# A change to a kernel

A Trainium2 kernel in raw Bass. Each change is traced through the code before it is run; then its result is given, and at the end why.

## The inputs

From the reference program:

~~~python
kernel_name = 'mk_adj_ffn_d1_adj_r2_58db5b'
~~~

The reference program's inputs, by name, type and shape:

~~~text
x: float32 [16, 512, 256]
adj: float32 [16, 512, 512]
L0_gnn_W1: float32 [512, 256]
L0_gnn_b1: float32 [512]
L0_gnn_gamma: float32 [512]
L0_gnn_beta: float32 [512]
L0_gnn_W2: float32 [256, 512]
L0_gnn_b2: float32 [256]
L0_ffn_router_w: float32 [256, 4]
L0_ffn_router_b: float32 [4]
L0_ffn_expert_w: float32 [4, 256, 256]
L0_ffn_expert_b: float32 [4, 256]
L0_ffn_out_w: float32 [256, 256]
L0_ffn_out_b: float32 [256]
L0_ffn_norm_w: float32 [256]
~~~

## The kernel

This version passes the check below. Parts that the changes do not touch are left out, as marked.

~~~python
from contextlib import ExitStack
import concourse.bass as bass
from concourse import mybir
ALU = mybir.AluOpType
ACT = mybir.ActivationFunctionType
F32 = mybir.dt.float32
F16 = mybir.dt.float16
BF16 = mybir.dt.bfloat16
I32 = mybir.dt.int32
X = mybir.AxisListType.X
P = 128
EPS_LN = 1e-5
EPS_RMS = 1e-6
XS = 2.0 ** 11
# ... lines 15 to 18 left out
def build(nc, x, adj, adjt, wrow, w1t, b1, gamma, beta, w2t, b2, rw, rb, ew, eb, ow, ob, nw, out):
    N, C, D = x.shape[0], adj.shape[1], x.shape[3]
    DH = w1t.shape[1]
    NE = ew.shape[1]
    CT, KD, KH = C // P, D // P, DH // P
    CG = 2
    assert (C, D, DH, NE) == (512, 256, 512, 4)
    with ExitStack() as ctx:
        def sb(name, shape, dt):
            return ctx.enter_context(nc.sbuf_tensor(name, shape, dt))
        def sem(name):
            return ctx.enter_context(nc.semaphore(name))
        bank = [ctx.enter_context(nc.psum_tensor(f"bank{i}", [P, 512], F32)) for i in range(8)]
        A1_BANK, D_BANK, A2_BANK, DEG_BANK = (0, 3), 2, (4, 1), 7
        DEG = slice(64, 64 + CT)
        A3_BANK, HNT_BANK, V_BANK, U_BANK, B3_BANK = (0, 3, 4, 1), (2, 0, 2, 0), (1, 2), (3, 4), (1, 2)
        XT_BANK, R_BANK, E_BANK, O_BANK = (5, 6), 7, (5, 6, 7, 5, 6, 7, 5, 6), (6, 7)
        MT_BANK, MB_BANK = 2, (3, 4, 3, 4)
# ... lines 37 to 44 left out
        ewh, ewl = sb("ewh", [P, KD, NE * D], F16), sb("ewl", [P, KD, NE * D], F16)
        owh, owl = sb("owh", [P, KD, D], F16), sb("owl", [P, KD, D], F16)
        rwh, rwl = sb("rwh", [P, KD, NE], F16), sb("rwl", [P, KD, NE], F16)
        gam, bet = sb("gam", [P, KH], F32), sb("bet", [P, KH], F32)
        b1b = sb("b1b", [P, DH], F32)
        nwb = sb("nwb", [P, D], F32)
        rbb = sb("rbb", [P, CT, NE], F32)
        ebcol = sb("ebcol", [P, NE * D // P], F32)
# ... lines 53 to 67 left out
        ksc = sb("ksc", [P, 8], F32)
        ident = sb("ident", [P, P], F32)
        ident16 = sb("ident16", [P, P], F16)
        one16 = sb("one16", [P, 1], F16)
        epsln, epsrms = sb("epsln", [P, CT], F32), sb("epsrms", [P, CT], F32)
        mhalf, mone = sb("mhalf", [P, CT], F32), sb("mone", [P, CT], F32)
        tri = sb("tri", [P, CT, NE, NE], F32)
        sel = sb("sel", [P, NE, P], F16)
# ... lines 76 to 78 left out
        xin = sb("xin", [P, CT, D], F32)
# ... lines 80 to 87 left out
        xn = sb("xn", [P, CT, D], F32)
        xsh, xsl = sb("xsh", [P, CT, D], F16), sb("xsl", [P, CT, D], F16)
        xb = sb("xb", [P, CT, D], F32)
        dmax, be = (sb(n, [P, CT], F32) for n in ("dmax", "be"))
# ... lines 92 to 103 left out
        x1 = sb("x1", [P, CT, D], F32)
# ... lines 105 to 107 left out
        x2 = sb("x2", [P, CT, D], F32)
        x2o = sb("x2o", [P, CT, D], F32)
        xth, xtl = sb("xth", [P, KD, C], F16), sb("xtl", [P, KD, C], F16)
        spare, spare_p = sb("spare", [P, 1], F32), sb("spare_p", [P, 1], F32)
        lg = sb("lg", [P, CT, NE], F32)
        ldf, tie, beat = (sb(n, [P, CT, NE, NE], F32) for n in ("ldf", "tie", "beat"))
        rank, lsel, arg, th, wt, mask = (sb(n, [P, CT, NE], F32) for n in ("rank", "lsel", "arg", "th", "wt", "mask"))
        lsum = sb("lsum", [P, CT], F32)
        silu = sb("silu", [P, 4, 512], F32)
        m16 = sb("m16", [P, CT, P], F16)
        mt16 = sb("mt16", [P, C], F16)
        comb = sb("comb", [P, KD, C], F32)
        cth, ctl = sb("cth", [P, KD, C], F16), sb("ctl", [P, KD, C], F16)
        y = sb("y", [P, CT, D], F32)
        ysq = sb("ysq", [P, D], F32)
        yms, yme, yrr = (sb(n, [P, CT], F32) for n in ("yms", "yme", "yrr"))
        yf = sb("yf", [P, CT, D], F32)
# ... lines 125 to 128 left out
        table_set, a_abs, b_abs, c_abs, a_hi, b_hi, c_hi = (
            sem(n) for n in ("table_set", "a_abs", "b_abs", "c_abs", "a_hi", "b_hi", "c_hi"))
        own, a_mag, b_mag, c_mag = (sem(n) for n in ("own", "a_mag", "b_mag", "c_mag"))
        a_scale, b_scale, c_scale = (sem(n) for n in ("a_scale", "b_scale", "c_scale"))
        a_lo, b_lo, c_lo, vb_dn = (sem(n) for n in ("a_lo", "b_lo", "c_lo", "vb_dn"))
        bw_rdy = sem("bw_rdy")
        x_in, adj_in, adjt_in, x1_st, out_st = sem("x_in"), sem("adj_in"), sem("adjt_in"), sem("x1_st"), sem("out_st")
        deg_rdy, a3_rdy, hnt_rdy = sem("deg_rdy"), sem("a3_rdy"), sem("hnt_rdy")
        a1_rdy, a2_rdy, v_rdy, u_rdy, b3_rdy = (sem(n) for n in ("a1_rdy", "a2_rdy", "v_rdy", "u_rdy", "b3_rdy"))
        xt_rdy, o_rdy = sem("xt_rdy"), sem("o_rdy")
        d_rdy, lg_rdy, mt_rdy = sem("d_rdy"), sem("lg_rdy"), sem("mt_rdy")
        mb_rdy = sem("mb_rdy")
        e_rdy = sem("e_rdy")
        a1_hi, relu_dn, hn_dn, hnt_hi, u_hi, x2_dn, sq_dn, xn_dn = (
            sem(n) for n in ("a1_hi", "relu_dn", "hn_dn", "hnt_hi", "u_hi", "x2_dn", "sq_dn", "xn_dn"))
        a2_hi, v_hi, xt_hi, ct_hi = (sem(n) for n in ("a2_hi", "v_hi", "xt_hi", "ct_hi"))
        xs_hi, th_dn, mt_cp = sem("xs_hi"), sem("th_dn"), sem("mt_cp")
        silu_dn = sem("silu_dn")
        h_made, ht_made, xs_lo, xstat, lg_dn, arg_dn, mask_dn = (
            sem(n) for n in ("h_made", "ht_made", "xs_lo", "xstat", "lg_dn", "arg_dn", "mask_dn"))
        d_step = sem("d_step")
        r_step = sem("r_step")
        a1_lo, z_dn, hbn_dn, hstat, hnt_lo, u_lo, x1_dn, ybn_dn, xbn_dn, yf_dn = (
            sem(n) for n in ("a1_lo", "z_dn", "hbn_dn", "hstat", "hnt_lo", "u_lo", "x1_dn", "ybn_dn", "xbn_dn", "yf_dn"))
# ... lines 153 to 172 stand in the diff
            sp.dma_start(wf[:, :, :], wrow).then_inc(wrow_in, 16)
            sp.dma_start(xin[:, :, :], x[0]).then_inc(x_in, 16)
            for dst, src in ((bet[:, :], beta), (gam[:, :], gamma),
                             (w2f[:, :, :], w2t.rearrange("(k p) f -> p k f", p=P))):
                sp.dma_start(dst, src).then_inc(b_in, 16)
            sp.dma_start(adjin[:, :, :], adj[0].rearrange("(t p) e -> p t e", p=P)).then_inc(adj_in, 16)
            for dst, src in ((w1f[:, :, :], w1t.rearrange("(k p) h -> p k h", p=P)),
                             (b1b[:, :], b1.to_broadcast([P, DH]))):
                sp.dma_start(dst, src).then_inc(a_in, 16)
            sp.dma_start(adjtin[:, :, :], adjt[0].rearrange("(t p) c -> p t c", p=P)).then_inc(adjt_in, 16)
            for dst, src in (
                (ewf[:, :, :].rearrange("p k (e h) -> p k e h", e=NE), ew.rearrange("(k p) e h -> p k e h", p=P)),
                (owf[:, :, :], ow.rearrange("(k p) h -> p k h", p=P)),
                (rwf[:, :, :], rw.rearrange("(k p) e -> p k e", p=P)),
                (ebcol[:, :], eb),
                (nwb[:, :], nw.to_broadcast([P, D])), (rbb[:, 0, :], rb.to_broadcast([P, NE])),
            ):
                sp.dma_start(dst, src).then_inc(c_in, 16)
            def body(sp, g, conv, ffn, late, prep):
                if prep:
                    sp.wait_ge(xn_dn, 4 * g + 4)
                    sp.dma_start(xin[:, :, :], x[g + 1]).then_inc(x_in, 16)
                    sp.wait_ge(h_made, g + 1)
                    sp.dma_start(adjin[:, :, :], adj[g + 1].rearrange("(t p) e -> p t e", p=P)).then_inc(adj_in, 16)
                    sp.wait_ge(ht_made, g + 1)
                    sp.dma_start(adjtin[:, :, :], adjt[g + 1].rearrange("(t p) c -> p t c", p=P)).then_inc(adjt_in, 16)
                if ffn:
                    f = g - 1
                    sp.wait_ge(x1_dn, 4 * f + 4)
                    sp.dma_start(out[f], x1[:, :, :]).then_inc(x1_st, 16)
                if conv:
                    sp.wait_ge(xn_dn, 4 * g + 4)
                    sp.dma_start(xb[:, :, :], xn[:, :, :]).then_inc(xn_kept, 16)
                if conv and not ffn:
                    sp.wait_ge(vb_dn, 1)
                    for part in range(3):
                        sp.dma_start(vbias[32 * part:32 * part + 1, :], vbparts[:, part, :]).then_inc(vb_row, 16)
                if ffn:
# ... lines 211 to 218 stand in the diff
            nc.gpsimd.memset(epsln[:, :], EPS_LN).then_inc(tables, 1)
            nc.gpsimd.memset(mhalf[:, :], -0.5).then_inc(tables, 1)
            nc.gpsimd.memset(mone[:, :], -1.0).then_inc(tables, 1)
            nc.gpsimd.memset(ident16[:, :], 0.0).then_inc(tables, 1)
            nc.gpsimd.memset(ident[:, :], 0.0).then_inc(tables, 1)
            nc.gpsimd.memset(tri[:, :, :, :], 1.0).then_inc(tables, 1)
            nc.gpsimd.memset(epsrms[:, :], EPS_RMS).then_inc(tables, 1)
            nc.gpsimd.memset(mags[:, :], 0.0).then_inc(tables, 1)
            nc.gpsimd.memset(ones4[:, :], 1.0).then_inc(tables, 1)
            nc.gpsimd.memset(ones[:, :], 1.0).then_inc(tables, 1)
            nc.gpsimd.memset(sel[:, :, :], 0.0).then_inc(tables, 1)
            nc.gpsimd.memset(vbias[:, :], 0.0).then_inc(tables, 1)
            nc.gpsimd.memset(m16[:, :, :], 0.0).then_inc(tables, 1)
            nc.gpsimd.memset(one16[:, :], 1.0).then_inc(tables, 1)
            gp.wait_ge(tables, 14)
            for m in (ident16, ident):
                gp.affine_select(out=m[:, :], in_=m[:, :], compare_op=ALU.not_equal, fill=1.0, base=0,
                                 pattern=[[-1, P]], channel_multiplier=1).then_inc(tables, 1)
            gp.affine_select(out=tri[:, :, :, :], in_=tri[:, :, :, :], compare_op=ALU.is_gt, fill=0.0, base=0,
                             pattern=[[0, CT], [1, NE], [-1, NE]], channel_multiplier=0).then_inc(tables, 1)
            for i, part in enumerate((0, NE)):
                gp.wait_ge(tables, 17 + i)
                gp.affine_select(out=sel[:, :, :], in_=sel[:, :, :], compare_op=ALU.not_equal, fill=1.0, base=-part,
# ... lines 242 to 250 left out
            ALL = slice(0, CT)
            def split_w():
# ... lines 253 to 258 left out
                gp.wait_ge(wp_dn, 3)
                tt(wr2[:, :, :], wr1[:, :, :], wparts[:, :, :, 1], ALU.subtract).then_inc(wp_dn, 1)
                gp.wait_ge(wp_dn, 4)
                nc.gpsimd.tensor_copy(wparts[:, :, :, 2], wr2[:, :, :]).then_inc(wp_dn, 1)
                gp.wait_ge(wp_dn, 5)
            def prep_x(g, again=True):
                if again:
                    gp.wait_ge(d_rdy, g)
                root(xstat, xmv, xve, xrs, xnm, xnb, xrs_st, g, 4, 0, ALL, 1, 1)
                if not again:
                    split_w()
                nc.gpsimd.tensor_copy(wcur[:, :, :], wparts[:, g, :, :]).then_inc(w_cur, 1)
            def add_x(g):
                gp.wait_ge(xn_kept, 16 * g + 16)
                gp.dma_start(xb[:, :, :], x[g], accum_op=ALU.add).then_inc(xb_x, 16)
            def add_b2(g):
                gp.wait_ge(xb_x, 16 * g + 16)
                tt(spare_p[:, :], mone[:, 0:1], mone[:, 0:1], ALU.mult)
                gp.dma_start(xb[:, :, :], b2, accum_op=ALU.add).then_inc(xb_dn, 16)
            def add_x2(f):
                gp.wait_ge(x2_dn, 4 * f + 4)
# ... lines 280 to 296 stand in the diff
                    add_x2(f)
                if conv and ffn:
                    add_x(g)
                if conv:
                    for t in range(CT):
                        root(hstat, hmv, hve, hrs, hnm, hnb, hrs_st, g, 16, 4 * t, slice(t, t + 1), 4, t + 1)
                    if not ffn:
# ... lines 304 to 320 stand in the diff
            def prep_x(g, tiles, again=True):
                if tiles[0] == 0:
                    act.wait_ge(xrs_st, 4 * g + 4)
                    if again:
                        act.wait_ge(xn_kept, 16 * g)
                        act.wait_ge(xs_lo, g)
                for t in tiles:
                    af(xn[:, t, :], xin[:, t, :], ACT.Identity, bias=xnb[:, t:t + 1],
                       scale=xrs[:, t:t + 1]).then_inc(xn_dn, 1)
            def prep_x_hi(g, again=True):
                act.wait_ge(xn_dn, 4 * g + 4)
                if again:
                    act.wait_ge(a1_rdy, 2 * g)
                af(xsh[:, :, :], xn[:, :, :], ACT.Copy, scale=XS).then_inc(xs_hi, 1)
            act.wait_ge(tables, 1)
            af(ysq[:, 0:1], epsln[:, 0:1], ACT.Silu).then_inc(table_set, 1)
            def flat3(t):
                return t[:, :, :].rearrange("p k n -> p (k n)")
            def setup_abs_a():
                act.wait_ge(a_in, 32)
                af(absbuf[:, 0, :], flat3(w1f), ACT.Abs).then_inc(a_abs, 1)
# ... lines 342 to 363 left out
            def expert(act, f, i):
# ... lines 365 to 367 left out
                af(silu[:, i % 4, :], bank[E_BANK[i]][:, :], ACT.Silu, bias=ebcol[:, i:i + 1],
                   scale=ksc[:, 2:3]).then_inc(silu_dn, 1)
# ... lines 370 to 375 left out
            def norm_h(act, g, t):
                act.wait_ge(hrs_st, 16 * g + 4 * t + 4)
                af(hn[:, t, :], r[:, t, :], ACT.Identity, bias=hnb[:, t:t + 1],
                   scale=hrs[:, t:t + 1]).then_inc(hn_dn, 1)
# ... lines 380 to 390 left out
            def squares(act, f, j):
                act.wait_ge(y_dn, 2 * f + j + 1)
                for t in range(CG * j, CG * j + CG):
                    if t > 0:
                        act.wait_ge(sq_dn, 4 * f + t)
                    af(ysq[:, :], y[:, t, :], ACT.Square, scale=D ** -0.5, accum_out=yms[:, t:t + 1]).then_inc(sq_dn, 1)
# ... lines 397 to 402 left out
            def x2_part(act, f, j):
                act.wait_ge(yrs_st, 8 * f + 4 * j + 4)
                for t in range(CG * j, CG * j + CG):
                    af(x2[:, t, :], x1[:, t, :], ACT.Identity, bias=ynb[:, t:t + 1],
                       scale=yrs[:, t:t + 1]).then_inc(x2_dn, 1)
            def body(act, g, conv, ffn, late, prep):
# ... lines 409 to 494 left out
                if conv:
                    v_part(act, g, 1)
                if conv:
                    for e in range(CT):
                        if e % CG == 0:
                            act.wait_ge(u_rdy, 2 * g + e // CG + 1)
                        af(uh[:, e, :], bank[U_BANK[e // CG]][:, D * (e % CG):D * (e % CG) + D], ACT.Copy,
                           scale=be[:, e:e + 1]).then_inc(u_hi, 1)
                if conv and not ffn:
# ... lines 504 to 513 stand in the diff
            TT, TS, STT = v.tensor_tensor, v.tensor_scalar, v.scalar_tensor_tensor
            count = [0]
            def done(ins):
                count[0] += 1
# ... lines 518 to 524 stand in the diff
                    dve.wait_ge(u_rdy, 2 * g)
                TS(h16[:, :, :], adjin[:, :, :], 0.0, None, ALU.not_equal).then_inc(h_made, 1)
            def prep_ht(g):
                dve.wait_ge(adjt_in, 16 * g + 16)
                TS(ht16[:, :, :], adjtin[:, :, :], 0.0, None, ALU.not_equal).then_inc(ht_made, 1)
            def prep_x_stats(g):
                dve.wait_ge(x_in, 16 * g + 16)
                for t in range(CT):
                    v.bn_stats(xbn[:, t, :], xin[:, t, :]).then_inc(xbn_dn, 1)
            def prep_x_aggr(g, again=True):
# ... lines 535 to 538 left out
                for t in range(CT):
                    ins = v.bn_aggr(xmv[:, t, :], xbn[:, t, :])
                ins.then_inc(xstat, 1)
            def prep_x_lo(g):
                dve.wait_ge(xs_hi, g + 1)
                STT(xsl[:, :, :], xn[:, :, :], XS, xsh[:, :, :], ALU.mult, ALU.subtract).then_inc(xs_lo, 1)
# ... lines 545 to 586 left out
            def setup_bias(src, n, col, scale, parts, s_dn):
                done(TS(bval[:, 0:n], src[:, :], wsc[:, col:col + 1], scale, ALU.mult, ALU.mult))
                for part in range(3):
                    ins = v.tensor_copy(parts[:, part, :], bval[:, 0:n])
# ... lines 591 to 655 left out
            def y_part(f, j):
                dve.wait_ge(o_rdy, 2 * f + j + 1)
                if j == 0:
                    dve.wait_ge(x2o_dn, 16 * f + 16)
                s = slice(CG * j, CG * j + CG)
                STT(y[:, s, :], bank[O_BANK[j]][:, :].rearrange("p (t d) -> p t d", t=CG), ksc[:, 3:4], x2o[:, s, :],
                    ALU.mult, ALU.add).then_inc(y_dn, 1)
            def a1_part(g, j):
                dve.wait_ge(a1_hi, 4 * g + CG * j + CG)
                for e in range(CG * j, CG * j + CG):
                    STT(a1l[:, e, :], bank[A1_BANK[j]][:, D * (e % CG):D * (e % CG) + D], be[:, e:e + 1], a1h[:, e, :],
                        ALU.mult, ALU.subtract).then_inc(a1_lo, 1)
            def d_vector(g):
                dve.wait_ge(d_rdy, g + 1)
                v.reduce_sum(dsum[:, :], bank[D_BANK][:, 0:CT * 4].rearrange("p (t w) -> p t w", w=4)[:, :, 0:3],
                             X).then_inc(d_step, 1)
                dve.wait_ge(d_step, 6 * g + 1)
                TS(dclip[:, :], dsum[:, :], 1.2e-38, None, ALU.max).then_inc(d_step, 1)
                dve.wait_ge(d_step, 6 * g + 2)
                v.reciprocal(drec[:, :], dclip[:, :]).then_inc(d_step, 1)
                dve.wait_ge(d_step, 6 * g + 3)
                STT(dn[:, :], dsum[:, :], 0.0, drec[:, :], ALU.is_gt, ALU.mult).then_inc(d_step, 1)
                dve.wait_ge(d_step, 6 * g + 4)
                TS(dna[:, :], dn[:, :], ksc[:, 0:1], None, ALU.mult).then_inc(d_step, 1)
            def route(f):
                dve.wait_ge(lg_rdy, f + 1)
                STT(lg[:, :, :], bank[R_BANK][:, 0:CT * NE].rearrange("p (t e) -> p t e", e=NE), ksc[:, 4:5],
                    rbb[:, :, :], ALU.mult, ALU.add).then_inc(lg_dn, 1)
                dve.wait_ge(lg_dn, f + 1)
# ... lines 685 to 693 stand in the diff
                STT(lsel[:, :, :], rank[:, :, :], 1.5, lg[:, :, :], ALU.is_lt, ALU.mult).then_inc(r_step, 1)
                dve.wait_ge(r_step, 9 * f + 5)
                v.reduce_sum(lsum[:, :], lsel[:, :, :], X).then_inc(r_step, 1)
                dve.wait_ge(r_step, 9 * f + 6)
                STT(arg[:, :, :], lsum[:, :].unsqueeze(2).to_broadcast([P, CT, NE]), -0.5, lg[:, :, :],
                    ALU.mult, ALU.add).then_inc(arg_dn, 1)
            def make_mask(f):
                dve.wait_ge(th_dn, f + 1)
                TS(wt[:, :, :], th[:, :, :], 0.5, 0.5, ALU.mult, ALU.add).then_inc(r_step, 1)
                dve.wait_ge(r_step, 9 * f + 7)
                STT(mask[:, :, :], rank[:, :, :], 1.5, wt[:, :, :], ALU.is_lt, ALU.mult).then_inc(r_step, 1)
                dve.wait_ge(r_step, 9 * f + 8)
                v.tensor_copy(m16[:, :, 0:NE], mask[:, :, :]).then_inc(r_step, 1)
                dve.wait_ge(r_step, 9 * f + 9)
                TT(m16[:, :, NE:2 * NE], mask[:, :, :], m16[:, :, 0:NE], ALU.subtract).then_inc(mask_dn, 1)
            def finish(q, tiles, last, again):
                if again and tiles[0] == 0:
                    dve.wait_ge(out_st, 32 * q)
                for t in tiles:
                    dve.wait_ge(rr_st, 2 * q + (4 if last and t >= CG else 2))
                    STT(yf[:, t, :], y[:, t, :], yrr[:, t:t + 1], nwb[:, :], ALU.mult, ALU.mult).then_inc(yf_dn, 1)
            def x1_half(g, j, again):
                if j == 0:
                    dve.wait_ge(xb_dn, 16 * g + 16)
                    dve.wait_ge(d_step, 6 * g + 6)
                    if again:
                        dve.wait_ge(x1_st, 16 * g)
                dve.wait_ge(b3_rdy, 2 * g + j + 1)
                for t in range(CG * j, CG * j + CG):
                    STT(x1[:, t, :], bank[B3_BANK[j]][:, D * (t % CG):D * (t % CG) + D],
                        dnb[:, t:t + 1], xb[:, t, :], ALU.mult, ALU.add).then_inc(x1_dn, 1)
            def stats_x1(g, j):
                for t in range(CG * j, CG * j + CG):
                    dve.wait_ge(x1_dn, 4 * g + t + 1)
                    v.bn_stats(ybn[:, t, :], x1[:, t, :]).then_inc(ybn_dn, 1)
                dve.wait_ge(ybn_dn, 4 * g + CG * j + CG)
                v.memset(spare[:, :], 0.0)
                for t in range(CG * j, CG * j + CG):
                    ins = v.bn_aggr(ymv[:, t, :], ybn[:, t, :])
                ins.then_inc(ystat, 1)
# ... lines 734 to 738 left out
            def body(dve, g, conv, ffn, late, prep):
# ... lines 740 to 851 left out
                if conv:
                    hnt_part(g, 3)
                    if not ffn:
                        largest(c_turn, slice(EX, RW + 1), 2, c_top)
                    v_part(g, 0)
                    if not ffn:
                        prep_x_stats(g + 1)
                        prep_x_aggr(g + 1)
                if ffn:
                    ct_part(f, 0)
                    ct_part(f, 1)
                if conv:
                    v_part(g, 1)
                    if not ffn:
# ... lines 866 to 872 stand in the diff
                        if e % CG == 0:
# ... lines 874 to 886 stand in the diff
            def three(outp, lh, ll, rh, rl, first, last):
                mm(outp, lh, rh, start=first, stop=False)
                mm(outp, lh, rl, start=False, stop=False)
                return mm(outp, ll, rh, start=False, stop=last)
            def beta_w2():
                pe.wait_ge(b_in, 48)
                for m in range(D // P):
                    for k in range(KH):
                        ins = mm(bank[6][:, m:m + 1], w2f[:, k, :].rearrange("p (n m) -> p m n", m=D // P)[:, m, :], bet[:, k:k + 1],
                                 start=(k == 0), stop=(k == KH - 1))
                ins.then_inc(bw_rdy, 1)
            def turn_mags(s_mag, cols, i, s_turn):
                pe.wait_ge(s_mag, 1)
                nc.tensor.transpose(bank[5][0:cols.stop - cols.start, P * i:P * i + P], mags[:, cols],
                                    ident[:, :]).then_inc(s_turn, 1)
            def spread_max(s_top, n, i, s_max):
                pe.wait_ge(s_top, 1)
                mm(bank[5][:, 384 + 8 * i:384 + 8 * i + n], ones4[0:n, :], topd[0:n, i, 0:n],
                   start=True, stop=True).then_inc(s_max, 1)
            def expert_half(f, i):
                if i == 2:
                    pe.wait_ge(lg_dn, f + 1)
                if i >= 3:
                    pe.wait_ge(silu_dn, 8 * f + i - 2)
                for k in range(KD):
                    ins = three(bank[E_BANK[i]][:, :], ewh[:, k, P * i:P * i + P], ewl[:, k, P * i:P * i + P],
                                xth[:, k, :], xtl[:, k, :], k == 0, k == KD - 1)
                ins.then_inc(e_rdy, 1)
            def transposed_mask(f):
                pe.wait_ge(mask_dn, f + 1)
                for t in range(CT):
                    ins = nc.tensor.transpose(bank[MT_BANK][:, 0:256].bitcast(F16)[:, P * t:P * t + P],
# ... lines 919 to 928 left out
            def transposed_h(g, t):
# ... lines 930 to 932 left out
                for k in range(KH):
                    ins = nc.tensor.transpose(bank[HNT_BANK[t]][:, P * k:P * k + P], hn[:, t, P * k:P * k + P], ident[:, :])
                ins.then_inc(hnt_rdy, 1)
            def v_tile(g, t):
# ... lines 937 to 941 left out
                for k in range(KH):
                    ins = three(b, hnth[:, t, P * k:P * k + P], hntl[:, t, P * k:P * k + P], w2h[:, k, :], w2l[:, k, :],
# ... lines 944 to 946 left out
            def out_product(f, j):
                pe.wait_ge(ct_lo, 2 * f + j + 1)
                for t in range(CG * j, CG * j + CG):
                    b = bank[O_BANK[j]][:, D * (t % CG):D * (t % CG) + D]
                    for k in range(KD):
                        ins = three(b, cth[:, k, P * t:P * t + P], ctl[:, k, P * t:P * t + P], owh[:, k, :], owl[:, k, :],
                                    k == 0, k == KD - 1)
                ins.then_inc(o_rdy, 1)
            def incidence(g, banks, weights, hi, lo, s_lo, per, s_rdy):
                def part(e, ks):
                    b = bank[banks[e // CG]][:, D * (e % CG):D * (e % CG) + D]
                    for k in ks:
                        mm(b, weights[:, k, P * e:P * e + P], hi[:, k, :], start=(k == 0), stop=False)
                        ins = mm(b, weights[:, k, P * e:P * e + P], lo[:, k, :], start=False, stop=(k == CT - 1))
                    return ins
# ... lines 962 to 982 left out
            def body(pe, g, conv, ffn, late, prep):
                f = g - 1
                if conv:
# ... lines 986 to 1013 left out
                    for t in range(CT):
                        for k in range(CT):
                            ins = mm(bank[D_BANK][:, 4 * t:4 * t + 3], ht16[:, k, P * t:P * t + P], wcur[:, k, :],
# ... lines 1017 to 1023 left out
                if ffn:
                    for j in range(2):
                        pe.wait_ge(x2_dn, 4 * f + CG * j + CG)
                        for k in range(KD):
                            for t in range(CG):
                                ins = nc.tensor.transpose(bank[XT_BANK[j]][:, 256 * k + P * t:256 * k + P * t + P],
# ... lines 1030 to 1035 left out
                if ffn:
# ... lines 1037 to 1039 left out
                    for t in range(CT):
                        for k in range(KD):
                            ins = three(bank[R_BANK][:, NE * t:NE * t + NE], xth[:, k, P * t:P * t + P],
# ... lines 1043 to 1048 left out
                if conv:
                    if not ffn:
                        pe.wait_ge(a_lo, 1)
                    for t in range(CT):
                        for k in range(KD):
                            if t == 0:
                                pe.wait_ge(a2_lo, 2 * g + k + 1)
                            ins = three(bank[A3_BANK[t]][:, :], a2h[:, k, P * t:P * t + P], a2l[:, k, P * t:P * t + P],
# ... lines 1057 to 1079 left out
                    pe.wait_ge(vb_row, 48)
                if conv:
                    v_tile(g, 0)
                    transposed_h(g, 2)
                    v_tile(g, 1)
                    transposed_h(g, 3)
                    v_tile(g, 2)
                if conv:
                    if not ffn:
                        turn_mags(c_mag, slice(EX, RW + 1), 2, c_turn)
# ... lines 1090 to 1105 stand in the diff
    import concourse.bacc as bacc
    from concourse.bass_utils import run_bass_kernel_spmd
    def arr(a):
        return np.ascontiguousarray(a)
    def by_partition(a):
        return arr(a.reshape(n, c // P, P, d).transpose(0, 2, 1, 3))
    def repeated(a):
        return arr(np.broadcast_to(np.asarray(a).reshape(1, 1, d), (P, c // P, d)))
    x, adj = np.asarray(x), np.asarray(adj)
    n, c, d = x.shape
# ... lines 1116 to 1142 left out
~~~

## The check

Each version is built for the chip and then run in the instruction-level simulator with its race detector on. The run must end, and the outputs must be finite and agree with the reference within bounds. A version can fail by a data race, a semaphore race, a deadlock, NaN or inf, wrong values, a read of memory that it has not written, or a refusal by the build. The simulator fills memory that was never written with NaN and refuses most reads of bytes that still belong to an earlier tile.

## Change 1, to the kernel above

~~~diff
--- before.py
+++ after.py
@@ -153,20 +153,24 @@
         ystat, be_max, be_dn = sem("ystat"), sem("be_max"), sem("be_dn")
         a2_lo, v_lo, xt_lo, ct_lo, y_dn = (sem(n) for n in ("a2_lo", "v_lo", "xt_lo", "ct_lo", "y_dn"))
         comb_st = sem("comb_st")
+        last_sum, last_w, last_dn, last_st = sem("last_sum"), sem("last_w"), sem("last_dn"), sem("last_st")
         xrs_st, yrs_st = sem("xrs_st"), sem("yrs_st")
         hrs_st = sem("hrs_st")
         rr_st = sem("rr_st")
         xn_kept, xb_x, xb_dn = sem("xn_kept"), sem("xb_x"), sem("xb_dn")
         w_cur, x2o_set, x2o_dn = sem("w_cur"), sem("x2o_set"), sem("x2o_dn")
-        def steps(eng, body):
+        LAST = N - 1
+        def silu_e(e):
+            return silu[:, 2 * (e % 2):2 * (e % 2) + 2, :]
+        T_E, T_XT, T_R, T_MB, T_O, T_ROW = (1, 2, 5), (5, 0), (3, 4), ((6, 7), (0, 3)), (6, 7), CG * P
+        def steps(eng, body, tail):
             body(eng, 0, conv=True, ffn=False, late=False, prep=True)
             body(eng, 1, conv=True, ffn=True, late=False, prep=True)
             body(eng, 2, conv=True, ffn=True, late=True, prep=True)
             with eng.Fori(3, N - 1) as g:
                 body(eng, g, conv=True, ffn=True, late=True, prep=True)
             body(eng, N - 1, conv=True, ffn=True, late=True, prep=False)
-            body(eng, N, conv=False, ffn=True, late=True, prep=False)
-            body(eng, N + 1, conv=False, ffn=False, late=True, prep=False)
+            tail(eng)
         block = ctx.enter_context(nc.Block())
         @block.sync
         def _(sp):
@@ -211,8 +215,17 @@
                     if late:
                         sp.wait_ge(y_dn, 2 * f)
                     sp.dma_start(x2o[:, :, :], ob).then_inc(x2o_set, 16)
-            steps(sp, body)
-            sp.wait_ge(out_st, 32 * N)
+            def tail(sp):
+                sp.wait_ge(xn_dn, 4 * N)
+                sp.dma_start(xin[:, :, :], ob).then_inc(x2o_set, 16)
+                sp.wait_ge(last_dn, CG)
+                sp.dma_start(out[LAST][:, 0:CG, :], xn[:, 0:CG, :]).then_inc(last_st, 16)
+                for t in range(CG, CT):
+                    sp.wait_ge(last_dn, t + 1)
+                    sp.dma_start(out[LAST][:, t:t + 1, :], xn[:, t:t + 1, :]).then_inc(last_st, 16)
+            steps(sp, body, tail)
+            sp.wait_ge(out_st, 32 * LAST)
+            sp.wait_ge(last_st, 16 * (1 + CG))
         @block.gpsimd
         def _(gp):
             tt = nc.gpsimd.tensor_tensor
@@ -280,17 +293,23 @@
                 gp.wait_ge(x2o_set, 16 * f + 16)
                 tt(spare_p[:, :], mone[:, 0:1], mone[:, 0:1], ALU.mult)
                 gp.dma_start(x2o[:, :, :], x2[:, :, :], accum_op=ALU.add).then_inc(x2o_dn, 16)
+            def roots_y(f, s, k):
+                gp.wait_ge(sq_dn, 4 * f + s.stop)
+                tt(yme[:, s], yms[:, s], epsrms[:, s], ALU.add).then_inc(rr_st, 1)
+                gp.wait_ge(rr_st, 2 * f + k + 1)
+                tt(yrr[:, s], yme[:, s], mhalf[:, s], ALU.pow).then_inc(rr_st, 1)
+            def add_yf(q, j):
+                s = slice(CG * j, CG * j + CG)
+                gp.wait_ge(yf_dn, 4 * q + CG * j + CG)
+                if j == 0:
+                    gp.wait_ge(x1_st, 16 * q + 16)
+                gp.dma_start(out[q][:, s, :], yf[:, s, :], accum_op=ALU.add).then_inc(out_st, 16)
             prep_x(0, again=False)
             def body(gp, g, conv, ffn, late, prep):
                 f, q = g - 1, g - 2
                 if late:
                     for j in range(2):
-                        s = slice(CG * j, CG * j + CG)
-                        gp.wait_ge(yf_dn, 4 * q + CG * j + CG)
-                        if j == 0:
-                            gp.wait_ge(x1_st, 16 * q + 16)
-                        gp.dma_start(out[q][:, s, :], yf[:, s, :],
-                                     accum_op=ALU.add).then_inc(out_st, 16)
+                        add_yf(q, j)
                 if prep and ffn:
                     prep_x(g + 1)
                 if ffn:
@@ -304,17 +323,28 @@
                         add_x(g)
                         prep_x(g + 1)
                     add_b2(g)
-                if ffn:
-                    for j in range(1 if conv else 2):
-                        s = ALL if conv else slice(CG * j, CG * j + CG)
-                        gp.wait_ge(sq_dn, 4 * f + s.stop)
-                        tt(yme[:, s], yms[:, s], epsrms[:, s], ALU.add).then_inc(rr_st, 1)
-                        gp.wait_ge(rr_st, 2 * f + 2 * j + 1)
-                        tt(yrr[:, s], yme[:, s], mhalf[:, s], ALU.pow).then_inc(rr_st, 1)
+                if ffn and prep:
+                    roots_y(f, ALL, 0)
                 if conv:
                     for j in range(2):
                         root(ystat, ymv, yve, yrs, ynm, ynb, yrs_st, g, 8, 4 * j, slice(CG * j, CG * j + CG), 2, j + 1)
-            steps(gp, body)
+            def tail(gp):
+                gp.wait_ge(x2_dn, 4 * LAST + 4)
+                gp.wait_ge(x2o_set, 16 * LAST + 16)
+                tt(spare_p[:, :], mone[:, 0:1], mone[:, 0:1], ALU.mult)
+                gp.dma_start(xin[:, :, :], x2[:, :, :], accum_op=ALU.add).then_inc(x2o_dn, 16)
+                roots_y(LAST - 1, ALL, 0)
+                for j in range(2):
+                    add_yf(LAST - 1, j)
+                s = slice(0, T_ROW)
+                for e in range(1, NE):
+                    gp.wait_ge(comb_st, 7 * LAST + e + 1)
+                    if e > 1:
+                        gp.wait_ge(last_sum, e - 1)
+                    tt(comb[:, :, s], comb[:, :, s], silu_e(e)[:, :, s], ALU.add).then_inc(last_sum, 1)
+                for j in range(2):
+                    roots_y(LAST, slice(CG * j, CG * j + CG), 2 * j)
+            steps(gp, body, tail)
         @block.scalar
         def _(act):
             af = nc.scalar.activation
@@ -504,10 +534,65 @@
                     prep_x(g + 1, range(CT))
                     prep_x_hi(g + 1)
                     setup_hi(c_scale, ((rwf, rwh, RW), (owf, owh, OW)), c_hi)
-                if ffn:
+                if ffn and prep:
                     squares(act, f, 0)
                     squares(act, f, 1)
-            steps(act, body)
+            def last_experts(act, h, e):
+                c = slice(T_ROW * h, T_ROW * h + T_ROW)
+                act.wait_ge(e_rdy, 8 * LAST + 4 * h + e + 1)
+                if e >= 2:
+                    if h == 0:
+                        act.wait_ge(comb_st, 7 * LAST + 1)
+                        if e == 3:
+                            act.wait_ge(last_sum, 1)
+                    else:
+                        act.wait_ge(comb_st, 7 * LAST + 4 + (1 if e == 2 else 3))
+                for m in range(2):
+                    i = 2 * e + m
+                    b = bank[T_E[(4 * h + e) % 3]][:, T_ROW * m:T_ROW * m + T_ROW]
+                    af(silu[:, i % 4, c], b, ACT.Silu, bias=ebcol[:, i:i + 1], scale=ksc[:, 2:3]).then_inc(silu_dn, 1)
+            def last_xt(act, h):
+                act.wait_ge(xt_rdy, 2 * LAST + h + 1)
+                af(xth[:, :, T_ROW * h:T_ROW * h + T_ROW],
+                   bank[T_XT[h]][:, :].rearrange("p (k c) -> p k c", k=KD), ACT.Copy, scale=XS).then_inc(xt_hi, 1)
+            def last_tanh(act, h):
+                s = slice(CG * h, CG * h + CG)
+                act.wait_ge(arg_dn, LAST + h + 1)
+                af(th[:, s, :], arg[:, s, :], ACT.Tanh).then_inc(th_dn, 1)
+            def last_mask(act, h):
+                act.wait_ge(mt_rdy, LAST + h + 1)
+                af(mt16[:, T_ROW * h:T_ROW * h + T_ROW], bank[T_R[h]][:, 0:P].bitcast(F16), ACT.Copy).then_inc(mt_cp, 1)
+            def last_ct(act, h):
+                if h == 0:
+                    act.wait_ge(last_sum, 3)
+                else:
+                    act.wait_ge(comb_st, 7 * LAST + 11)
+                c = slice(T_ROW * h, T_ROW * h + T_ROW)
+                af(cth[:, :, c], comb[:, :, c], ACT.Copy, scale=ksc[:, 5:6]).then_inc(ct_hi, 1)
+            def tail(act):
+                x2_part(act, LAST, 0)
+                last_xt(act, 0)
+                x2_part(act, LAST, 1)
+                last_xt(act, 1)
+                squares(act, LAST - 1, 0)
+                squares(act, LAST - 1, 1)
+                last_experts(act, 0, 0)
+                last_tanh(act, 0)
+                last_experts(act, 0, 1)
+                last_tanh(act, 1)
+                last_mask(act, 0)
+                last_experts(act, 0, 2)
+                last_experts(act, 0, 3)
+                last_mask(act, 1)
+                last_experts(act, 1, 0)
+                last_experts(act, 1, 1)
+                last_ct(act, 0)
+                last_experts(act, 1, 2)
+                last_experts(act, 1, 3)
+                last_ct(act, 1)
+                squares(act, LAST, 0)
+                squares(act, LAST, 1)
+            steps(act, body, tail)
         @block.vector
         def _(dve):
             v = nc.vector
@@ -518,7 +603,7 @@
                 ins.then_inc(own, 1)
                 dve.wait_ge(own, count[0])
             def flat(t):
-                return t[:, :, :, :].rearrange("p t e j -> p (t e j)")
+                return t.rearrange("p t e j -> p (t e j)")
             def prep_h(g, again=True):
                 dve.wait_ge(adj_in, 16 * g + 16)
                 if again:
@@ -685,9 +770,9 @@
                 TT(ldf[:, :, :, :], lg[:, :, :].unsqueeze(2).to_broadcast([P, CT, NE, NE]),
                    lg[:, :, :].unsqueeze(3).to_broadcast([P, CT, NE, NE]), ALU.subtract).then_inc(r_step, 1)
                 dve.wait_ge(r_step, 9 * f + 1)
-                STT(flat(tie), flat(ldf), 0.0, flat(tri), ALU.is_ge, ALU.mult).then_inc(r_step, 1)
+                STT(flat(tie[:, :, :, :]), flat(ldf[:, :, :, :]), 0.0, flat(tri[:, :, :, :]), ALU.is_ge, ALU.mult).then_inc(r_step, 1)
                 dve.wait_ge(r_step, 9 * f + 2)
-                STT(flat(beat), flat(ldf), 0.0, flat(tie), ALU.is_gt, ALU.max).then_inc(r_step, 1)
+                STT(flat(beat[:, :, :, :]), flat(ldf[:, :, :, :]), 0.0, flat(tie[:, :, :, :]), ALU.is_gt, ALU.max).then_inc(r_step, 1)
                 dve.wait_ge(r_step, 9 * f + 3)
                 v.reduce_sum(rank[:, :, :], beat[:, :, :, :], X).then_inc(r_step, 1)
                 dve.wait_ge(r_step, 9 * f + 4)
@@ -866,7 +951,7 @@
                         setup_scale_c()
                 if prep and ffn:
                     prep_x_lo(g + 1)
-                if ffn:
+                if ffn and prep:
                     y_part(f, 0)
                 if conv:
                     for e in range(CT):
@@ -874,13 +959,111 @@
                             dve.wait_ge(u_hi, 4 * g + e + CG)
                         STT(ul[:, e, :], bank[U_BANK[e // CG]][:, D * (e % CG):D * (e % CG) + D],
                             be[:, e:e + 1], uh[:, e, :], ALU.mult, ALU.subtract).then_inc(u_lo, 1)
-                if ffn:
+                if ffn and prep:
                     y_part(f, 1)
                 if prep:
                     prep_h(g + 1)
                     if not ffn:
                         prep_x_lo(g + 1)
-            steps(dve, body)
+            def last_route(h):
+                s = slice(CG * h, CG * h + CG)
+                step = 9 * LAST + 9 * h
+                dve.wait_ge(lg_rdy, LAST + h + 1)
+                STT(lg[:, s, :], bank[T_R[h]][:, 0:CG * NE].rearrange("p (t e) -> p t e", e=NE), ksc[:, 4:5],
+                    rbb[:, s, :], ALU.mult, ALU.add).then_inc(lg_dn, 1)
+                dve.wait_ge(lg_dn, LAST + h + 1)
+                TT(ldf[:, s, :, :], lg[:, s, :].unsqueeze(2).to_broadcast([P, CG, NE, NE]),
+                   lg[:, s, :].unsqueeze(3).to_broadcast([P, CG, NE, NE]), ALU.subtract).then_inc(r_step, 1)
+                dve.wait_ge(r_step, step + 1)
+                STT(flat(tie[:, s, :, :]), flat(ldf[:, s, :, :]), 0.0, flat(tri[:, s, :, :]), ALU.is_ge, ALU.mult).then_inc(r_step, 1)
+                dve.wait_ge(r_step, step + 2)
+                STT(flat(beat[:, s, :, :]), flat(ldf[:, s, :, :]), 0.0, flat(tie[:, s, :, :]), ALU.is_gt, ALU.max).then_inc(r_step, 1)
+                dve.wait_ge(r_step, step + 3)
+                v.reduce_sum(rank[:, s, :], beat[:, s, :, :], X).then_inc(r_step, 1)
+                dve.wait_ge(r_step, step + 4)
+                STT(lsel[:, s, :], rank[:, s, :], 1.5, lg[:, s, :], ALU.is_lt, ALU.mult).then_inc(r_step, 1)
+                dve.wait_ge(r_step, step + 5)
+                v.reduce_sum(lsum[:, s], lsel[:, s, :], X).then_inc(r_step, 1)
+                dve.wait_ge(r_step, step + 6)
+                STT(arg[:, s, :], lsum[:, s].unsqueeze(2).to_broadcast([P, CG, NE]), -0.5, lg[:, s, :],
+                    ALU.mult, ALU.add).then_inc(arg_dn, 1)
+            def last_mask(h):
+                s = slice(CG * h, CG * h + CG)
+                step = 9 * LAST + 9 * h
+                dve.wait_ge(th_dn, LAST + h + 1)
+                TS(wt[:, s, :], th[:, s, :], 0.5, 0.5, ALU.mult, ALU.add).then_inc(r_step, 1)
+                dve.wait_ge(r_step, step + 7)
+                STT(mask[:, s, :], rank[:, s, :], 1.5, wt[:, s, :], ALU.is_lt, ALU.mult).then_inc(r_step, 1)
+                dve.wait_ge(r_step, step + 8)
+                v.tensor_copy(m16[:, s, 0:NE], mask[:, s, :]).then_inc(r_step, 1)
+                dve.wait_ge(r_step, step + 9)
+                TT(m16[:, s, NE:2 * NE], mask[:, s, :], m16[:, s, 0:NE], ALU.subtract).then_inc(mask_dn, 1)
+            def last_xt(h):
+                c = slice(T_ROW * h, T_ROW * h + T_ROW)
+                dve.wait_ge(xt_hi, 2 * LAST + h + 1)
+                STT(xtl[:, :, c], bank[T_XT[h]][:, :].rearrange("p (k c) -> p k c", k=KD), XS, xth[:, :, c],
+                    ALU.mult, ALU.subtract).then_inc(xt_lo, 1)
+            def last_weigh(h, e):
+                c = slice(T_ROW * h, T_ROW * h + T_ROW)
+                m = bank[T_MB[h][e // 2]][:, T_ROW * (e % 2):T_ROW * (e % 2) + T_ROW]
+                dve.wait_ge(mb_rdy, 4 * LAST + 4 * h + e + 1)
+                dve.wait_ge(silu_dn, 8 * LAST + 8 * h + 2 * e + 2)
+                dst = comb if e == 0 else silu_e(e)
+                TT(dst[:, :, c], silu_e(e)[:, :, c], m.unsqueeze(1).to_broadcast([P, KD, T_ROW]),
+                   ALU.mult).then_inc(comb_st, 1)
+            def last_add(e):
+                c = slice(T_ROW, 2 * T_ROW)
+                dve.wait_ge(comb_st, 7 * LAST + 4 + 2 * e)
+                TT(comb[:, :, c], comb[:, :, c], silu_e(e)[:, :, c], ALU.add).then_inc(comb_st, 1)
+            def last_ct(h):
+                c = slice(T_ROW * h, T_ROW * h + T_ROW)
+                dve.wait_ge(ct_hi, 2 * LAST + h + 1)
+                STT(ctl[:, :, c], comb[:, :, c], ksc[:, 5:6], cth[:, :, c], ALU.mult, ALU.subtract).then_inc(ct_lo, 1)
+            def last_y(h):
+                s = slice(CG * h, CG * h + CG)
+                dve.wait_ge(o_rdy, 2 * LAST + h + 1)
+                if h == 0:
+                    dve.wait_ge(x2o_dn, 16 * LAST + 16)
+                STT(y[:, s, :], bank[T_O[h]][:, :].rearrange("p (t d) -> p t d", t=CG), ksc[:, 3:4], xin[:, s, :],
+                    ALU.mult, ALU.add).then_inc(y_dn, 1)
+                dve.wait_ge(y_dn, 2 * LAST + h + 1)
+                TT(xb[:, s, :], y[:, s, :], nwb[:, :].unsqueeze(1).to_broadcast([P, CG, D]), ALU.mult).then_inc(last_w, 1)
+            def last_out(h):
+                dve.wait_ge(last_w, h + 1)
+                dve.wait_ge(rr_st, 2 * LAST + 2 * h + 2)
+                for t in range(CG * h, CG * h + CG):
+                    STT(xn[:, t, :], xb[:, t, :], yrr[:, t:t + 1], x1[:, t, :], ALU.mult, ALU.add).then_inc(last_dn, 1)
+            def tail(dve):
+                x1_half(LAST, 0, True)
+                stats_x1(LAST, 0)
+                x1_half(LAST, 1, True)
+                stats_x1(LAST, 1)
+                y_part(LAST - 1, 0)
+                y_part(LAST - 1, 1)
+                last_xt(0)
+                last_xt(1)
+                last_route(0)
+                last_route(1)
+                last_mask(0)
+                last_mask(1)
+                finish(LAST - 1, (0, 1), False, True)
+                finish(LAST - 1, (2, 3), False, False)
+                for e in range(NE):
+                    last_weigh(0, e)
+                last_weigh(1, 0)
+                last_weigh(1, 1)
+                last_add(1)
+                last_ct(0)
+                last_weigh(1, 2)
+                last_add(2)
+                last_weigh(1, 3)
+                last_add(3)
+                last_y(0)
+                last_ct(1)
+                last_out(0)
+                last_y(1)
+                last_out(1)
+            steps(dve, body, tail)
         @block.tensor
         def _(pe):
             mm = nc.tensor.matmul
@@ -1090,16 +1273,96 @@
                     v_tile(g, 3)
                     if not ffn:
                         spread_max(c_top, 4, 2, c_max)
-                if ffn:
+                if ffn and prep:
                     out_product(f, 0)
                 if conv:
                     incidence(g, U_BANK, h16, vh, vl, v_lo, 2, u_rdy)
-                if ffn:
+                if ffn and prep:
                     out_product(f, 1)
                 if conv:
                     incidence(g, B3_BANK, ht16, uh, ul, u_lo, 4, b3_rdy)
+            def last_turn(h):
+                pe.wait_ge(x2_dn, 4 * LAST + CG * h + CG)
+                for k in range(KD):
+                    for t in range(CG):
+                        ins = nc.tensor.transpose(bank[T_XT[h]][:, 256 * k + P * t:256 * k + P * t + P],
+                                                  x2[:, CG * h + t, P * k:P * k + P], ident[:, :])
+                ins.then_inc(xt_rdy, 1)
+            def last_router(h):
+                pe.wait_ge(xt_lo, 2 * LAST + h + 1)
+                for t in range(CG):
+                    for k in range(KD):
+                        c = slice(T_ROW * h + P * t, T_ROW * h + P * t + P)
+                        ins = three(bank[T_R[h]][:, NE * t:NE * t + NE], xth[:, k, c], xtl[:, k, c], rwh[:, k, :],
+                                    rwl[:, k, :], k == 0, k == KD - 1)
+                ins.then_inc(lg_rdy, 1)
+            def last_experts(h, e):
+                u = 4 * h + e
+                c = slice(T_ROW * h, T_ROW * h + T_ROW)
+                if u < 3:
+                    pe.wait_ge(x1_dn, 4 * N)
+                else:
+                    pe.wait_ge(silu_dn, 8 * LAST + 2 * (u - 3) + 2)
+                for m in range(2):
+                    i = 2 * e + m
+                    b = bank[T_E[u % 3]][:, T_ROW * m:T_ROW * m + T_ROW]
+                    for k in range(KD):
+                        ins = three(b, ewh[:, k, P * i:P * i + P], ewl[:, k, P * i:P * i + P], xth[:, k, c], xtl[:, k, c],
+                                    k == 0, k == KD - 1)
+                ins.then_inc(e_rdy, 1)
+            def last_turn_mask(h):
+                pe.wait_ge(mask_dn, LAST + h + 1)
+                for t in range(CG):
+                    ins = nc.tensor.transpose(bank[T_R[h]][:, 0:P].bitcast(F16)[:, P * t:P * t + P],
+                                              m16[:, CG * h + t, :], ident16[:, :])
+                ins.then_inc(mt_rdy, 1)
+            def last_rows(h):
+                pe.wait_ge(mt_cp, LAST + h + 1)
+                if h == 0:
+                    pe.wait_ge(y_dn, 2 * LAST)
+                for e in range(NE):
+                    mm(bank[T_MB[h][e // 2]][:, T_ROW * (e % 2):T_ROW * (e % 2) + T_ROW], sel[:, e, :],
+                       mt16[:, T_ROW * h:T_ROW * h + T_ROW], start=True, stop=True).then_inc(mb_rdy, 1)
+            def last_out(h):
+                def part(first):
+                    for t in range(CG):
+                        b = bank[T_O[h]][:, D * t:D * t + D]
+                        c = slice(T_ROW * h + P * t, T_ROW * h + P * t + P)
+                        for k in range(KD):
+                            if first:
+                                mm(b, cth[:, k, c], owh[:, k, :], start=(k == 0), stop=False)
+                                mm(b, cth[:, k, c], owl[:, k, :], start=False, stop=False)
+                            else:
+                                ins = mm(b, ctl[:, k, c], owh[:, k, :], start=False, stop=(k == KD - 1))
+                    if not first:
+                        ins.then_inc(o_rdy, 1)
+                pe.wait_ge(ct_hi, 2 * LAST + h + 1)
+                part(True)
+                pe.wait_ge(ct_lo, 2 * LAST + h + 1)
+                part(False)
+            def tail(pe):
+                out_product(LAST - 1, 0)
+                out_product(LAST - 1, 1)
+                last_turn(0)
+                last_turn(1)
+                last_router(0)
+                last_experts(0, 0)
+                last_experts(0, 1)
+                last_router(1)
+                last_experts(0, 2)
+                last_turn_mask(0)
+                last_experts(0, 3)
+                last_rows(0)
+                last_turn_mask(1)
+                last_experts(1, 0)
+                last_rows(1)
+                last_experts(1, 1)
+                last_experts(1, 2)
+                last_experts(1, 3)
+                last_out(0)
+                last_out(1)
             pe.wait_ge(tables, 19)
-            steps(pe, body)
+            steps(pe, body, tail)
 def kernel(x, adj, L0_gnn_W1, L0_gnn_b1, L0_gnn_gamma, L0_gnn_beta, L0_gnn_W2, L0_gnn_b2, L0_ffn_router_w,
            L0_ffn_router_b, L0_ffn_expert_w, L0_ffn_expert_b, L0_ffn_out_w, L0_ffn_out_b, L0_ffn_norm_w):
     import numpy as np
~~~

### Trace

1. The diff in order.
 - Semaphores `last_sum`, `last_w`, `last_dn`, `last_st` are added, with bank tables `T_E`, `T_XT`, `T_R`, `T_MB`, `T_O`. `steps` drops bodies N and N+1 and calls `tail`.
 - SP tail: `ob` into `xin`, then stores of `xn` to `out[LAST]`; the final waits change.
 - Pool: `roots_y` and `add_yf` are factored out. The tail accumulates `x2` into `xin`, sums half 0 of `comb`, and takes roots.
 - ACT: `squares` moves under `ffn and prep`. The tail holds x2, xt, experts, tanh, mask, ct and squares by halves.
 - DVE: `flat` takes an AP and `y_part` moves under `prep`. The tail holds `last_route`, `last_mask`, `last_weigh`, `last_add`, `last_ct`, `last_y`, `last_out`.
 - PE: `out_product` moves under `prep`. The tail holds transposes, router, experts, rows and the output product in two parts.

2. Work removed from body N-1 (L = LAST = N-1). Are y, squares, roots and the output product for f = L-1 lost? PE tail opens with `out_product(LAST - 1, 0)` and `(…, 1)`, DVE has `y_part(LAST - 1, …)`, ACT has `squares(act, LAST - 1, …)`, and Pool has `roots_y(LAST - 1, ALL, 0)`. Each appears once, so `y_dn` reaches 2L and `sq_dn` 4L. Nothing is lost.

3. `xin` as the new x2o. SP waits `xn_dn >= 4N`, so the last normalisation has read `xin`. Its `x2o_set` goes 16L to 16L+16, and Pool waits for 16L+16 and for `x2_dn` 4L+4 before accumulating. `x2o_dn` goes to 16L+16, which `last_y(0)` awaits. The Trainium skill says a full DMA increment means the data has landed. This chain closes.

4. PSUM at the head of the tail. `last_turn(0)` writes bank 5 and waits `x2_dn` 4L+2. ACT is strict FIFO by the skill, and its earlier expert reads precede `x2_part`. `last_turn(1)` uses bank 0, whose A3 and HNT users feed `x1`, hence `x2`. `last_experts` with u = 0, 1 takes banks 1 and 2 after `x1_dn >= 4N`, the end of the B3 reads. u = 2 takes bank 5 after `last_router(0)` waited `xt_lo` 2L+1. Banks 3 and 4 for `T_R` were U banks, drained before B3 ran through `u_lo`. No collision appears.

5. Do ACT and PE reach the masks? ACT runs experts (0,0), then `last_tanh(0)` waiting `arg_dn` L+1, then experts (0,1), then `last_tanh(1)` waiting `arg_dn` L+2. PE runs router 0, experts 0 and 1, router 1, which gives `lg_rdy` L+1 and L+2. Nothing on PE before router 1 needs the masks. So DVE can take both logits, and the question moves to its own step counts.

6. DVE `r_step`, per sample in the passing code. `route` increments at ldf, tie, beat, rank, lsel and lsum: six. `make_mask` increments at wt, mask and the m16 copy: three. The last of each goes to `arg_dn` and `mask_dn`. That makes nine, agreeing with `9 * f + 9`. After samples 0 to L-1 the value is 9L.

7. The new order is `last_route(0)`, `last_route(1)`, `last_mask(0)`, `last_mask(1)`. `last_route(0)` has step = 9L. ldf gives 9L+1 and the wait `step + 1` passes. tie gives +2, beat +3, rank +4, lsel +5, lsum +6, and `step + 6` passes. `arg` increments `arg_dn` only. The value is 9L+6.

8. `last_route(1)` has `step = 9 * LAST + 9 * h` = 9L+9. After `lg_rdy` L+2 and `lg_dn` L+2, its ldf instruction increments `r_step` to 9L+7. The next line is `dve.wait_ge(r_step, step + 1)`, which asks for 9L+10. Can anything else supply three more? The three are the wt, mask and m16-copy increments of `last_mask(0)`. Those are issued by the same DVE stream, after `last_route(1)`. Pool's roots use `rr_st`, `xrs_st`, `hrs_st` and `yrs_st`, and the printed ACT and PE parts never increment `r_step`. With N = 5, say, L = 4: `r_step` stands at 43 and the wait is for 46. DVE stops there on every schedule. Offset 9h would fit only if mask 0 ran before route 1.

9. Consequence elsewhere. ACT waits in `last_tanh(1)` for `arg_dn` L+2, PE waits in `last_turn_mask(0)` for `mask_dn` L+1, and Pool waits in `add_yf(LAST - 1, 0)` for `yf_dn` from `finish`, which follows on DVE. SP waits on `last_dn`. Nothing releases the stream.

10. The remaining counts in the tail. `comb_st`: half 0 gives 7L+1 to +4. Then weigh (1,0) +5, (1,1) +6, add 1 waits +6 and gives +7, weigh (1,2) +8, add 2 waits +8 and gives +9, weigh (1,3) +10, add 3 waits +10 and gives +11. `last_ct(1)` waits +11, and half 1's ACT reuse waits are +5 and +7. These agree. `mb_rdy` waits of 4L+4h+e+1 match one increment per row product.

11. PE `last_out`. `part(True)` for t = 0 opens columns 0:256 of bank 6 with `start=True`, then t = 1 opens columns 256:512 with `start=True`. By the skill's PSUM page the second start clears the written bits of the whole bank. `part(False)` at t = 0, k = 0 uses `start=False` on cleared bits and overwrites the hi sums with the ctl term. Tiles 0 and 2 would be wrong, but this code lies after the masks, so execution never arrives.

12. Operands: `lsum[:, s]` is [P, 2] unsqueezed, the `flat(...)` slices stay contiguous, and Pool's `comb` sum has SBUF operands only. No refusal is seen in printed lines, and no race is found before step 8.

13. Weighing. Two faults stand. The one met first is certain on every schedule: DVE waits for `r_step` 9L+10 with the value at 9L+7 and its only remaining source behind it. The overwritten accumulation in `last_out` would give wrong values on a chip but sits beyond that wait. The forecast is a hang in the tail.

Verdict before the run: it deadlocks (chance of passing: 2 in 100).

### Result

The version failed with a semaphore race.

~~~text
SemaphoreRace: Pool (I-586) waits for semaphore $211 x2o_set >= 240, which can be met by SP (I-152) (incremented it to 240) and also by SP (I-154) (incremented it to 256): on hardware the wait may pass after either.
~~~

## Trying a fix

Pool's `add_x2(14)` waits for `x2o_set` 240. SP's load of `ob` in body N-1 brings 240; its new load into `xin` brings 256, so LAST is 15. The SP tail waits only for `xn_dn >= 4 * N`, ordering that load after neither Pool's wait nor the first completion; step 3 missed this. Waiting for `x2o_dn >= 16 * LAST` orders it after both; waiting on `x2o_set` would order only completions. ACT's tail rewrites `x2` before `squares(LAST - 1)`, whose `y_dn` wait had covered the DMA's read, so it gets that wait too. Steps 8 and 11 hold: masks must interleave with routes to fit `9 * h`, and each `last_out` tile must close before its bank's next start.

~~~diff
--- before.py
+++ after.py
@@ -218,4 +218,5 @@
             def tail(sp):
                 sp.wait_ge(xn_dn, 4 * N)
+                sp.wait_ge(x2o_dn, 16 * LAST)
                 sp.dma_start(xin[:, :, :], ob).then_inc(x2o_set, 16)
                 sp.wait_ge(last_dn, CG)
@@ -571,4 +572,5 @@
                 af(cth[:, :, c], comb[:, :, c], ACT.Copy, scale=ksc[:, 5:6]).then_inc(ct_hi, 1)
             def tail(act):
+                act.wait_ge(x2o_dn, 16 * LAST)
                 x2_part(act, LAST, 0)
                 last_xt(act, 0)
@@ -1044,6 +1046,6 @@
                 last_xt(1)
                 last_route(0)
+                last_mask(0)
                 last_route(1)
-                last_mask(0)
                 last_mask(1)
                 finish(LAST - 1, (0, 1), False, True)
@@ -1325,20 +1327,16 @@
                        mt16[:, T_ROW * h:T_ROW * h + T_ROW], start=True, stop=True).then_inc(mb_rdy, 1)
             def last_out(h):
-                def part(first):
-                    for t in range(CG):
-                        b = bank[T_O[h]][:, D * t:D * t + D]
-                        c = slice(T_ROW * h + P * t, T_ROW * h + P * t + P)
-                        for k in range(KD):
-                            if first:
-                                mm(b, cth[:, k, c], owh[:, k, :], start=(k == 0), stop=False)
-                                mm(b, cth[:, k, c], owl[:, k, :], start=False, stop=False)
-                            else:
-                                ins = mm(b, ctl[:, k, c], owh[:, k, :], start=False, stop=(k == KD - 1))
-                    if not first:
-                        ins.then_inc(o_rdy, 1)
                 pe.wait_ge(ct_hi, 2 * LAST + h + 1)
-                part(True)
-                pe.wait_ge(ct_lo, 2 * LAST + h + 1)
-                part(False)
+                for t in range(CG):
+                    b = bank[T_O[h]][:, D * t:D * t + D]
+                    c = slice(T_ROW * h + P * t, T_ROW * h + P * t + P)
+                    for k in range(KD):
+                        mm(b, cth[:, k, c], owh[:, k, :], start=(k == 0), stop=False)
+                        mm(b, cth[:, k, c], owl[:, k, :], start=False, stop=False)
+                    if t == 0:
+                        pe.wait_ge(ct_lo, 2 * LAST + h + 1)
+                    for k in range(KD):
+                        ins = mm(b, ctl[:, k, c], owh[:, k, :], start=False, stop=(k == KD - 1))
+                ins.then_inc(o_rdy, 1)
             def tail(pe):
                 out_product(LAST - 1, 0)
~~~

The increment to 256 now follows the completed accumulate, hence Pool's wait for 240. `x2o_dn` reaches 16L without anything from a tail, so neither new wait can close a cycle. With mask 0 before route 1, `r_step` stands at 9L+9 when route 1 starts, and tanh 0 needs only `arg_dn` L+1. The output product closes tile by tile. The remaining risk is an ordering that rests on left-out body lines. Chance of passing: 77 in 100.

The patched version failed with a data race.

~~~text
PsumBankConflict: PSUM bank conflict (core 0): DVE READ(bank6) and the earlier PE WRITE(bank6) both use PSUM bank 6, partitions 0-31, and nothing orders them: the earlier instruction is PE instruction #5554 and engine DVE is only synchronized with PE instructions through #5553. Two engines may not access one 2048-byte PSUM bank within the same 32-partition quadrant at the same time, reads included and whether or not their bytes overlap (here partitions 0-127 on PE and 0-127 on DVE): the bank is one single-ported RAM per partition and the hardware does not arbitrate. On trn2 the NEFF runs to completion and NRT reports TRAINIUM_NC_ERROR_TYPE_PSUM_COLLISION (NRT_EXEC_COMPLETED_WITH_ERR, code 1004), a colliding read can return corrupted data and a colliding Activation or DVE write is mostly dropped; measured for every pairing of a PE write, an Activation read or write and a DVE read or write in one block, clean across quadrants and across banks. Order the two with a semaphore wait, or put them on different banks. (neuron-cc's scheduler fences such pairs, in a pass concourse does not run;
~~~

### A second try, on top of the first

The `x2o_set` race is gone; a PSUM fault it hid now shows, at a place the first patch left alone. `last_rows(0)` writes four row products, each raising `mb_rdy`. `T_MB[0]` puts e = 0 and e = 1 in the two halves of bank 6, e = 2 and e = 3 in bank 7. `last_weigh(0, 0)` waits only for `4 * LAST + 1`, so DVE reads bank 6 while PE's next product, one instruction later, may still write it. That fits the message: DVE is ordered behind #5553, the conflicting write is #5554. The read must wait until its bank's second product is done: a count of 2 for the first pair, 4 for the second. The same slip holds in bank 7 and, for half 1, bank 0. One expression in `last_weigh` mends all three.

~~~diff
--- before.py
+++ after.py
@@ -1009,5 +1009,5 @@
                 c = slice(T_ROW * h, T_ROW * h + T_ROW)
                 m = bank[T_MB[h][e // 2]][:, T_ROW * (e % 2):T_ROW * (e % 2) + T_ROW]
-                dve.wait_ge(mb_rdy, 4 * LAST + 4 * h + e + 1)
+                dve.wait_ge(mb_rdy, 4 * LAST + 4 * h + 2 * (e // 2) + 2)
                 dve.wait_ge(silu_dn, 8 * LAST + 8 * h + 2 * e + 2)
                 dst = comb if e == 0 else silu_e(e)
~~~

The four products of one `last_rows` call are issued without a wait between them, so the higher counts 2, 2, 4, 4 are always reached and no cycle arises. Every other tail reader waits for a semaphore raised after the last write to its bank: `e_rdy`, `xt_rdy` or `xt_hi`, `lg_rdy`, `mt_rdy`, `o_rdy`, `b3_rdy`. What remains is a later fault in the tail or one resting on left-out lines. Chance of passing: 84 in 100.

The patched version passed the check.

The last run confirms both patches together; it was not run on a chip, and no hunk was tested alone. The reported races are cured. ACT's new wait rests on reading the code, part of which is left out: no message named a fault there. In the second try "waits only for `4 * LAST + 1`" leaves out that `last_weigh(0, 0)` also waits for `silu_dn`, which orders no product of `last_rows`. Route 1 no longer precedes mask 0, and tile 1's high products now follow `ct_lo`.

## Why change 1 failed

The Trainium skill's DMA page decides the first fault: when two DMAs in flight share a semaphore, early completions of the later one can fill the earlier one's count. A chip can be harmed: Pool could accumulate before `ob` has fully landed. In the loop, `sp.wait_ge(y_dn, 2 * f)` gave the protection. The PSUM page decides the second: two engines may not use one bank and quadrant together, even at disjoint columns.

The trace in hindsight. Step 3 went wrong. It took "Its `x2o_set` goes 16L to 16L+16" and tested only the tail's wait, assuming 16L was complete and consumed. The tail lacks the loop's `y_dn` gate, and its `xn_dn` wait repeats body 15's, so it holds nothing back. Step 12's "no race is found before step 8" and step 13's "Two faults stand" are false for the same reason: the race of step 3 and the bank conflict behind step 10 are missing from them.

Step 8's arithmetic holds: at LAST = 15, `r_step` stands at 142 against a wait for 145. That hang was not reported; the race was reported first. In the patched version mask 0 supplies the three missing increments before route 1. Step 11's cleared bits also follow from the PSUM page, and in the patched version each tile is finished before the next one starts. Neither was run alone.

Step 10 matched the `mb_rdy` counts but ignored banks, so it passed a wait that covers one product of a bank and leaves the other in flight. The second run exposed that.

To carry over. When a tail adds one more DMA on a loop's semaphore, check that it is ordered after the consumer's wait for the previous value, or after the increments which that wait counted, as well as checking the new wait's count. When two products write one PSUM bank and quadrant, let the reader wait for both, hold the second product until the first has been read, or give them different banks.
